# A change to a kernel

A Trainium2 kernel in raw Bass. Each change is traced through the code before it is run; then its result is given, and at the end why.

## The inputs

The reference program's inputs, by name, type and shape:

~~~text
L0_attn_x: float32 [8, 512, 128]
L0_attn_proj_mat: float32 [8, 128]
L0_attn_Wq: float32 [128, 128]
L0_attn_bq: float32 [128]
L0_attn_Wk: float32 [128, 128]
L0_attn_bk: float32 [128]
L0_attn_Wv: float32 [128, 128]
L0_attn_bv: float32 [128]
L0_attn_Wo: float32 [128, 128]
L0_attn_bo: float32 [128]
L0_ffn_W1: float32 [8, 128, 512]
L0_ffn_b1: float32 [8, 512]
L0_ffn_W2: float32 [8, 512, 128]
L0_ffn_b2: float32 [8, 128]
L0_ffn_Wr: float32 [128, 8]
L0_ffn_br: float32 [8]
~~~

## The kernel

This version passes the check below. Parts that the changes do not touch are left out, as marked.

~~~python
import math
from contextlib import ExitStack
import concourse.bass as bass
from concourse import mybir
F32 = mybir.dt.float32
U32 = mybir.dt.uint32
BF16 = mybir.dt.bfloat16
F16 = mybir.dt.float16
ALU = mybir.AluOpType
ACT = mybir.ActivationFunctionType
AX = mybir.AxisListType
P = 128
BATCH, LEN = 8, 512
LT = LEN // P
TILES = BATCH * LT
HEADS, DH = 16, 8
HG = 4
G = HEADS // HG
PADH = P // G
FEAT = 128
SPL = 3
PADW = PADH + DH
STK = SPL * SPL * DH
EXP, HID, HT = 8, 512, 4
UC = 1024
UNITS = 2 * HG * G * LEN // UC
HALF = UNITS // 2
# ... lines 28 to 34 stand in the diff
MAGIC = 12582912.0
TWO_PI = 6.2831850051879883
EPS = 1e-5
KV_SCALE = 1.0 / FEAT
MAGIC_LAST = 0.5 - 1.0 / 256
TOPK = 2
ROWS = BATCH * LEN
REGION = ROWS + P
XW = P + 3
N_TILES = 72
UNROLL = 8
RING_X = UNROLL
QUAD = UNROLL // 2
# ... lines 48 to 51 left out
W_RING = 4
EARLY_TILES = 40
EARLY_BATCHES = 6
BIAS_E = EXP // 2
# ... lines 56 to 61 left out
def build(nc, x, proj, Wq, bq, Wk, bk, Wv, bv, Wo, bo, W1, b1, W2, b2, Wr, br,
          c_ident, c_negi, c_mask, c_iota, c_base, c_tile, c_tri, c_tok, c_pad, out):
    parts_dram = nc.dram_tensor("parts_dram", [BATCH, 2, SPL, P, LEN], BF16).ap()
# ... lines 65 to 69 left out
    with ctx:
        def sb(name, shape, dt=F32):
            return ctx.enter_context(nc.sbuf_tensor(name, shape, dt))
        def sem(name):
            return ctx.enter_context(nc.semaphore(name))
        ident = sb("ident", [P, P])
# ... lines 76 to 93 left out
        wr_s = sb("wr_s", [P, EXP])
        br_bc = sb("br_bc", [P, EXP])
        iota = sb("iota", [P, EXP])
# ... lines 97 to 102 stand in the diff
        pad_rows = sb("pad_rows", [P, XW])
        rows_s = sb("rows_s", [P, LT, XW])
        ends_u = sb("ends_u", [P, EXP], U32)
# ... lines 106 to 161 left out
        assert free_at[0] >= BATCH * TOPK * LEN
        tflat = qk_f[:, :, :].rearrange("p s n -> p (s n)")
        table_at = [0]
# ... lines 165 to 177 stand in the diff
        mv_f = take(BATCH * LT * 2).rearrange("p (r t n) -> p r t n", r=BATCH, t=LT)
        rstd_f = take(BATCH * LT).rearrange("p (r t) -> p r t", r=BATCH)
        shift_f = take(BATCH * LT).rearrange("p (r t) -> p r t", r=BATCH)
        ang = ctx.enter_context(nc.psum_tensor("ang", [P, 3, UC], F32))
        misc = ctx.enter_context(nc.psum_tensor("misc", [P, 2, 512], F32))
        banks = [ang[:, i // 2, (i % 2) * 512:(i % 2) * 512 + 512] for i in range(6)] + \
                [misc[:, i, :] for i in range(2)]
# ... lines 185 to 187 left out
        s = {n: sem(n) for n in (
            "k_in", "qv_in", "bias_in", "proj_in", "negi_in", "late_in", "wload", "xload", "xin_in", "v_zero", "consts",
            "raw_T", "raw_ev", "pad_ok", "setup", "sel_0", "sel_ok", "sel_mm", "sel_ev",
            "angles", "rounded", "reduced", "sines", "sq_v", "sq_p",
            "xT_mm", "xT_ev", "q_mm", "q_ev", "k_mm", "k_ev", "v_mm", "v_ev", "split", "parts_out",
# ... lines 193 to 200 stand in the diff
            "held",
        )}
        stk_in = [[sem(f"stk_in{side}{g}") for g in range(HG)] for side in range(2)]
# ... lines 204 to 207 left out
        def wait(eng, name, per, b, off):
            sm = s[name] if isinstance(name, str) else name
            if isinstance(b, int):
                if per * b + off > 0:
                    eng.wait_ge(sm, per * b + off)
            else:
                eng.wait_ge(sm, b * per + off)
# ... lines 215 to 223 left out
                eng.wait_ge(s["xb_p"], n + 1 - on_dve)
        def back(i, r, n):
            return (i, r - n) if r >= n else (i - 1, r - n + UNROLL)
# ... lines 227 to 232 stand in the diff
            last = N_TILES // UNROLL
            for i in range(last + 1):
                steps(i, i == 0, i == last)
        def entries(engine, table, i, most):
            cols = table[0:1, i * UNROLL:(i + 1) * UNROLL] if isinstance(i, int) \
                else table[0:1, bass.ds(i * UNROLL, UNROLL)]
            return nc.values_load_multi_w_load_instructions(cols, engines=[engine], min_val=0, max_val=most)[1]
# ... lines 240 to 242 left out
        def split(eng, b, side):
# ... lines 244 to 247 left out
            eng.tensor_tensor(f, f, p[:, 0, :], ALU.subtract).then_inc(s["split"], 1)
            hold(eng, "split", 6, b, n + 1)
            eng.tensor_copy(p[:, 1, :], f).then_inc(s["split"], 1)
            wait(eng, "split", 6, b, n + 2)
            eng.tensor_tensor(p[:, 2, :], f, p[:, 1, :], ALU.subtract).then_inc(s["split"], 1)
        def add_bo(eng, b):
# ... lines 254 to 256 left out
            eng.tensor_tensor(xb, xb, over(bo_bc[:, :].unsqueeze(1), [P, LT, P]), ALU.add).then_inc(s["bo_ok"], 1)
        @block.sync
        def _(sp):
            sp.dma_start(w_raw[:, 0, :], Wk).then_inc(s["k_in"], 16)
            sp.dma_start(w_raw[:, 1, :], Wq).then_inc(s["qv_in"], 16)
            sp.dma_start(pr[:, 0, :], proj.unsqueeze(0).broadcast_to([SPL * SPL, DH, FEAT])).then_inc(s["proj_in"], 16)
# ... lines 263 to 266 left out
            ):
                sp.dma_start(dst, src).then_inc(s["late_in"], 16)
            def stack(b):
                def write(side):
                    hold(sp, "split", 6, b, 3 * side + 3)
                    dst = parts_dram[b, side].rearrange("i r n -> r i n")
                    sp.dma_start(dst, parts[:, side, :, :]).then_inc(s["parts_out"], 16)
                    hold(sp, "parts_out", 32, b, 16 * side + 16)
                def read(side, hg):
                    hold(sp, "angles", UNITS, b, HALF * side + 2 * hg + 2 - UNITS)
                    rows = parts_dram[b, side].rearrange("i (d h) n -> (i d) (h n)", d=DH)
                    src = rows[:, hg * G * LEN:(hg + 1) * G * LEN]
                    for j in range(SPL):
                        sp.dma_start(stk[j * SPL * DH:(j + 1) * SPL * DH, side, hg, :, :].rearrange("p g n -> p (g n)"),
                                     src).then_inc(stk_in[side][hg], 16)
# ... lines 282 to 291 left out
            for t in range(BATCH):
                sp.dma_start(x_all[:, t * LT:(t + 1) * LT, :], x_rows[t]).then_inc(s["xload"], 16)
            sp.dma_start(wr_s[:, :], Wr).then_inc(s["wload"], 16)
# ... lines 295 to 300 stand in the diff
            for q in range(LT):
                sp.dma_start(rows_s[q * P // LT:(q + 1) * P // LT, :, P:P + 2], own[q]).then_inc(s["wload"], 16)
            def load_second(lo, hi):
                for x_e in range(lo, hi):
                    sp.dma_start(experts[:, x_e, AT_W2:AT_B2].rearrange("p (j d) -> p j d", j=HT),
                                 W2[x_e].rearrange("(j p) d -> p j d", p=P)).then_inc(s["w2_in"], 16)
            def load_first(lo, hi):
                sp.dma_start(experts[:, lo:hi, 0:HID], W1[lo:hi].rearrange("e d h -> d e h")).then_inc(s["w1_in"], 16)
            for b in range(1, BATCH - 1):
# ... lines 310 to 315 left out
                if b == 3:
                    sp.dma_start(experts[:, :, AT_B2:AT_B1], b2.unsqueeze(0).broadcast_to([P, EXP, P]))\
                        .then_inc(s["b2_in"], 16)
            stack(BATCH - 1)
            sp.dma_start(routed_dram[EXP * REGION:EXP * REGION + P, :], pad_rows[:, :]).then_inc(s["pads_in"], 16)
            sp.wait_ge(s["tab_ok"], 2)
            rows = entries(mybir.EngineType.SP, tab_row, 0, (EXP + 1) * REGION - P)
            sp.wait_ge(s["scattered"], 16 * TOPK * LT * EARLY_BATCHES)
# ... lines 324 to 332 left out
            for i in range(1, N_TILES // UNROLL):
                if i == EARLY_TILES // UNROLL:
                    sp.wait_ge(s["pads_at"], 1)
                    ends = nc.values_load_multi_w_load_instructions(
# ... lines 337 to 342 left out
                rows = entries(mybir.EngineType.SP, tab_row, i, (EXP + 1) * REGION - P)
# ... lines 344 to 356 left out
        def _(pe):
# ... lines 358 to 361 left out
            def x_T(b, *free):
# ... lines 363 to 365 left out
                for t in range(LT):
                    mm = pe.transpose(misc[:, 0, t * P:(t + 1) * P], x_in[:, t, :], ident[:, :])
# ... lines 368 to 373 left out
            def v_product(b, bank, *free):
                wait(pe, *free)
                for t in range(LT):
                    mm = pe.matmul(misc[:, bank, t * P:(t + 1) * P], xT[:, t * P:(t + 1) * P], wT[:, 2, :],
# ... lines 378 to 381 left out
            for i in (1, 2):
                mm = pe.transpose(raw_bank[1][:, (i - 1) * P:i * P], w_raw[:, i, :], ident[:, :])
# ... lines 384 to 429 left out
            def reduce_turns(b, ph, u):
                wait(pe, "rounded", UNITS, b, u + 1)
                for t in range(2):
                    mm = pe.matmul(ang[:, slot(ph, u), t * 512:(t + 1) * 512], negi[:, :],
                                   turns[:, u % 2, t * 512:(t + 1) * 512], start=False, stop=True,
                                   skip_group_check=True)
# ... lines 436 to 439 left out
            def kv_product(b, u, *free):
# ... lines 441 to 445 left out
                for t in range(2):
                    for g in range(G):
                        at = (t * G + g) * FEAT
                        mm = pe.matmul(misc[32 * g:32 * g + 32, 0, 0:2 * FEAT].rearrange("p (a m) -> p a m", a=2),
# ... lines 450 to 452 left out
                                       skip_group_check=True)
                mm.then_inc(s["kvT_mm"], 1)
            def kv_turn(b):
# ... lines 456 to 459 left out
                for t in range(LT):
                    mm = pe.matmul(o[:, P:2 * P], minus_2[:, :], dense(v_pad[:, t, :, :]),
# ... lines 462 to 467 left out
            def out_product(b, hg, a, *free):
# ... lines 469 to 473 left out
                if hg == 0 and a == 0:
                    wait(pe, "kv_ev", 1, b, 1)
                    wait(pe, *free)
                for g in range(G):
                    mm = pe.matmul(misc[32 * g:32 * g + 32, 1, :], kv_pad[:, a, g, hg * PADH:(hg + 1) * PADH],
                                   feats[:, 2 * hg + g // 2, a, (g % 2) * LEN:(g % 2 + 1) * LEN],
                                   start=(hg == 0 and a == 0), stop=(hg == HG - 1 and a == 1),
                                   skip_group_check=True)
                if a == 1:
                    mm.then_inc(s["out_mm"], 1)
            def wo_product(b):
                wait(pe, "out_ev", 1, b, 1)
                for t in range(LT):
                    mm = pe.matmul(misc[:, 1, t * P:(t + 1) * P], outT[:, t * P:(t + 1) * P], woT[:, :],
                                   start=True, stop=True)
                mm.then_inc(s["wo_mm"], 1)
            def rows_T(b, *free):
                wait(pe, "xn_ok", 1, b, 1)
                wait(pe, *free)
                for t in range(LT):
                    mm = pe.transpose(misc[:, 1, t * P:(t + 1) * P], rows_s[:, t, 0:P], ident[:, :])
                mm.then_inc(s["xr_mm"], 1)
            def logits(b, *free):
                wait(pe, "xr_ev", 1, b, 1)
                wait(pe, *free)
                for t in range(LT):
                    mm = pe.matmul(misc[:, 1, t * EXP:(t + 1) * EXP], xr_T[:, t * P:(t + 1) * P], wr_s[:, :],
                                   start=True, stop=True)
                mm.then_inc(s["lg_mm"], 1)
            def ranks(b, *free):
                wait(pe, "picked", 1, b, 1)
                wait(pe, *free)
                o = misc[:, 1, :]
                n = LT * EXP
                pe.matmul(o[:, 0:n], tri[:, :], picks[:, :], start=True, stop=False, skip_group_check=True)
                for t in range(1, LT):
                    pe.matmul(o[:, t * EXP:n], ones_b[:, :], picks[:, 0:n - t * EXP],
                              start=False, stop=False, skip_group_check=True)
                for t in range(LT):
# ... lines 513 to 518 stand in the diff
                wait(pe, *free)
                for x_e in range(h * BIAS_E, (h + 1) * BIAS_E):
                    at = (x_e % BIAS_E) * P
                    for j in range(HT):
                        b1_col = b1_s[:, x_e * HT + j:x_e * HT + j + 1]
                        mm = pe.matmul(misc[32 * j:32 * j + 32, 0, at:at + P], b1_col.broadcast_to([P, 32]),
                                       experts[:, x_e, AT_W2 + j * P:AT_W2 + (j + 1) * P],
                                       start=True, stop=True, skip_group_check=True)
                mm.then_inc(s["bp_mm"], 1)
            def bias_final(h, *free):
                pe.wait_ge(s["bp_ev"], h + 1)
                wait(pe, *free)
                pe.matmul(misc[:, 1, :], part_32[:, :].broadcast_to([P, P]), bias_part[h], start=True, stop=True)\
                    .then_inc(s["b2_mm"], 1)
            def body(b, ph):
                first = isinstance(b, int) and b == 0
                last = isinstance(b, int) and b == BATCH - 1
                for u in range(UNITS):
# ... lines 537 to 541 left out
                    if last and u == 0:
                        bias_partial(0, "v_ev", 1, b, 1)
                    if u == 1 and not last:
# ... lines 545 to 553 left out
                    if last and u in (6, 7):
                        bias_final(u - 6, *(("y_ok", 1, b, 0) if u == 6 else ("b2_ok", 1, 0, 1)))
                    if last and u == 2:
                        bias_partial(1, "bp_ev", 1, 0, 1)
                    for step in (k for k, at in enumerate(KV_LAST if last else KV_STEP) if at == u):
                        kv_product(b, step, *(("raw_ev", 1, b, 3) if first else ("bp_ev", 1, 0, 2) if last
# ... lines 560 to 562 left out
                    if u == 6 and not last:
                        project(0, 1, b + 1, *(("v_ev", 1, b, 1) if first else ("y_ok", 1, b, 0)))
                    if u == 7 and not last:
                        project(1, 1, b + 1, "k_ev", 1, b, 2)
                    if u == 8 and not first:
# ... lines 568 to 573 stand in the diff
                            ranks(b - 1, "lg_ok", 1, b, 0)
                    if u == 13:
                        out_product(b, 0, 0, *(("q_ev", 1, b, 2) if first else ("based", 1, b, 0)))
# ... lines 577 to 580 left out
                    if u == 15:
                        out_product(b, 1, 1)
                        if not last:
# ... lines 584 to 591 left out
            def x_turn(i, r):
# ... lines 593 to 596 left out
                pe.transpose(xT_bank[r % 2][:, 0:P], xg[:, r % RING_X, 0:P], ident[:, :]).then_inc(s["xT_t"], 1)
            def first_layer(i, r):
# ... lines 599 to 603 left out
                for j in range(HT):
                    mm = pe.matmul(h_bank[r % 2][:, j * P:(j + 1) * P], w_now[:, r % W_RING, j * P:(j + 1) * P],
                                   xgT[:, r % 2, :], start=True, stop=True)
                mm.then_inc(s["h_t"], 1)
            def second_layer(i, r):
                wait(pe, "h_e", UNROLL, i, r + 1)
                wait(pe, "y_e", UNROLL, i, r - 1)
                for j in range(HT):
                    mm = pe.matmul(y_bank[r % 2][:, 0:P], hidT[:, r % 2, j * P:(j + 1) * P],
                                   w_now[:, r % W_RING, AT_W2 + j * P:AT_W2 + (j + 1) * P],
                                   start=(j == 0), stop=(j == HT - 1))
                mm.then_inc(s["y_t"], 1)
            def steps(i, head, tail):
                for r in range(UNROLL):
# ... lines 618 to 622 left out
                    if n == 11:
                        rows_T(e - 1, "y_ok", 1, e, 0)
                    if n == 14:
# ... lines 626 to 631 stand in the diff
                                         and i == N_TILES // UNROLL - 1):
                        x_turn(i, r + 2)
            reduce_turns(e, e % RING, -1)
# ... lines 635 to 640 left out
            tile_steps(steps)
        @block.scalar
        def _(act):
            def out_evac(b):
# ... lines 645 to 647 left out
                act.activation(outT[:, :], misc[:, 1, :], ACT.Identity, bias=c_sum[:, :]).then_inc(s["out_ev"], 1)
            def proj_evac(b, side, bank):
                wait(act, "kq"[side] + "_mm", 1, b, 1)
                wait(act, "split", 6, b, 3 * side - 3)
                wait(act, "parts_out", 32, b, 16 * side - 16)
                act.activation(parts[:, side, 0, :], misc[:, bank, :], ACT.Identity,
                               bias=bqk_t[:, side:side + 1], scale=TURN)
                act.activation(qk_f[:, side, :], misc[:, bank, :], ACT.Identity,
                               bias=bqk_t[:, side:side + 1], scale=TURN).then_inc(s["kq"[side] + "_ev"], 1)
# ... lines 657 to 666 left out
            def rows_evac(b):
                wait(act, "xr_mm", 1, b, 1)
                act.activation(xr_T[:, :], misc[:, 1, :], ACT.Copy).then_inc(s["xr_ev"], 1)
# ... lines 670 to 674 left out
            def normalize(b):
                wait(act, "ln_shift", 1, b, 1)
                wait(act, "scattered", 16 * TOPK * LT, b, 0)
                for t in range(LT):
                    ins = act.activation(rows_s[:, t, 0:P], y[:, t, :], ACT.Identity,
                                         bias=shift[:, t:t + 1], scale=rstd[:, t:t + 1])
# ... lines 681 to 694 left out
            for half in range(2):
                at = slice(half * LEN // 2, (half + 1) * LEN // 2)
                act.activation(stk[:, 0, 0, :, at], sel_out[0:STK, :, at], ACT.Copy).then_inc(s["sel_ev"], 1)
            def body(b, ph):
                first = isinstance(b, int) and b == 0
                last = isinstance(b, int) and b == BATCH - 1
# ... lines 701 to 765 left out
        def _(dve):
# ... lines 767 to 800 left out
            def chain(ins):
                n_set[0] += 1
                ins.then_inc(s["setup"], 1)
                dve.wait_ge(s["setup"], n_set[0])
# ... lines 805 to 859 left out
            def statistics(b):
                wait(dve, "y_ok", 1, b, 1)
                for t in range(LT):
                    ins = dve.bn_stats(stats[:, t, :], y[:, t, :])
                ins.then_inc(s["ln_stat"], 1)
            def moments(b):
                hold(dve, "ln_stat", 1, b, 1)
                for t in range(LT):
                    ins = dve.bn_aggr(mv[:, t, :], stats[:, t, :])
# ... lines 869 to 872 left out
                                  over(br_bc[:, :].unsqueeze(1), tile8), ALU.add).then_inc(s["lg_ok"], 1)
            def largest(b):
                hold(dve, "lg_ok", 1, b, 1)
                for t in range(LT):
                    ins = dve.max(top8[:, t, :], lg[:, t, :])
                ins.then_inc(s["top_ok"], 1)
            def which(b):
                hold(dve, "top_ok", 1, b, 1)
                for t in range(LT):
                    ins = dve.max_index(idx8[:, t, :], top8[:, t, :], lg[:, t, :])
                ins.then_inc(s["idx_ok"], 1)
            n_picks = LT * EXP
            def take_ranks(b):
                wait(dve, "rk_mm", 1, b, 1)
                wait(dve, "based", 1, b, 0)
                dve.tensor_tensor(slot_m[:, :, :], misc[:, 1, 0:n_picks].rearrange("p (t e) -> p t e", e=EXP),
                                  over(base[:, :].unsqueeze(1), tile8), ALU.add).then_inc(s["slot_ok"], 1)
            def move_base(b):
                wait(dve, "slot_ok", 1, b, 1)
                dve.tensor_tensor(base[:, :], misc[:, 1, n_picks:n_picks + EXP], base[:, :], ALU.add)\
                    .then_inc(s["based"], 1)
            def slot_numbers(b):
                wait(dve, "slotk_ok", 1, b, 1)
                with nc.allow_low_precision(reason="one whole number among zeros, kept exactly"):
                    dve.tensor_reduce(slots[:, :, :], slot_k[:, :, :, :], AX.X, ALU.add).then_inc(s["slots_ok"], 1)
            def residual(b):
                wait(dve, "wo_mm", 1, b, 1)
                dve.wait_ge(s["bo_ok"], BATCH)
                dve.wait_ge(s["wload"], 16 * N_WLOADS)
                xb = x_all[:, b * LT:(b + 1) * LT, :] if isinstance(b, int) else x_all[:, bass.ds(b * LT, LT), :]
                dve.tensor_tensor(y[:, :, :], misc[:, 1, :].rearrange("p (t d) -> p t d", t=LT), xb, ALU.add)\
                    .then_inc(s["y_ok"], 1)
            def wo_evac():
                dve.wait_ge(s["raw_T"], 3)
                b1_T = misc[:, 0, P:P + EXP * HT]
                dve.tensor_copy(b1_s[:, :], b1_T)
                dve.tensor_scalar(experts[:, :, AT_B1:WROW], b1_T.rearrange("p (e j) -> p e j", e=EXP), -1.0, None,
                                  ALU.mult).then_inc(s["b1_ok"], 1)
                dve.tensor_copy(woT[:, :], misc[:, 0, 0:P]).then_inc(s["raw_ev"], 1)
            def bias_add(h):
                dve.wait_ge(s["b2_mm"], h + 1)
                dve.wait_ge(s["b2_in"], 16)
                b2_h = experts[:, h * BIAS_E:(h + 1) * BIAS_E, AT_B2:AT_B1]
                dve.tensor_tensor(b2_h, misc[:, 1, :].rearrange("p (e d) -> p e d", e=BIAS_E), b2_h, ALU.add)\
                    .then_inc(s["b2_ok"], 1)
            n_rt = [0]
            def rchain(ins):
# ... lines 920 to 970 stand in the diff
            def body(b, ph):
                first = isinstance(b, int) and b == 0
                last = isinstance(b, int) and b == BATCH - 1
                for u in range(UNITS):
                    for step, piece in (() if first else BEFORE_ROUND):
                        if u == step:
                            piece(b - 1)
                    for step, piece in (LAST_ROUND if last else ()):
                        if u == step:
                            piece(u - LAST_ROUND[0][0])
# ... lines 981 to 983 left out
                    for step, piece in (() if first else AFTER_ROUND):
                        if u == step:
                            piece(b - 1)
                    if u == 14:
                        c_evac(b)
                    if not (first and u < 2):
                        square(b, u - 2)
# ... lines 991 to 996 stand in the diff
                        late_setup()
                        dve.wait_ge(s["v_zero"], 2)
# ... lines 999 to 1006 left out
                    if u == 15 and not last:
                        v_evac(b + 1, 0)
            sequences(body)
            e = BATCH
            square(e, -2)
# ... lines 1012 to 1018 stand in the diff
                dve.tensor_copy(xgT[:, r % 2, :], xT_bank[r % 2][:, 0:P]).then_inc(s["xT_e"], 1)
            def relu(i, r):
                wait(dve, "h_t", UNROLL, i, r + 1)
                wait(dve, "y_t", UNROLL, i, r - 1)
                cube = [P, HT, P]
                dve.tensor_tensor(hidT[:, r % 2, :].rearrange("p (j n) -> p j n", j=HT),
                                  h_bank[r % 2].rearrange("p (j n) -> p j n", j=HT),
                                  over(w_now[:, r % W_RING, AT_B1:WROW].unsqueeze(2), cube), ALU.max)\
                    .then_inc(s["h_e"], 1)
            def targets(i, q):
                at = slice(q * QUAD, (q + 1) * QUAD)
                now = 2 * QUAD * i + q * QUAD
                cols = (lambda v: v[:, now:now + QUAD].unsqueeze(2)) if isinstance(now, int) \
                    else (lambda v: v[:, bass.ds(now, QUAD)].unsqueeze(2))
# ... lines 1033 to 1035 left out
                dve.tensor_tensor(first_pick[:, at, :], xg[:, at, P:P + 1], cols(e_w), ALU.is_equal)
                dve.scalar_tensor_tensor(out=spare[:, at, :], in0=xg[:, at, P:P + 1], scalar=0.0, in1=cols(spare_f),
                                         op0=ALU.is_lt, op1=ALU.mult).then_inc(s["pick1"], 1)
                wait(dve, "pick1", TOPK, i, q + 1)
                dve.scalar_tensor_tensor(out=gap[:, at, :], in0=first_pick[:, at, :], scalar=-0.5,
                                         in1=xg[:, at, P + 2:XW], op0=ALU.add, op1=ALU.mult).then_inc(s["gap_ok"], 1)
                wait(dve, "gap_ok", TOPK, i, q + 1)
                dve.scalar_tensor_tensor(out=first_pick[:, at, :], in0=first_pick[:, at, :], scalar=-float(ROWS),
# ... lines 1044 to 1048 left out
            def output(i, r):
                wait(dve, "y_t", UNROLL, i, r + 1)
                wait(dve, "xbg_ok", UNROLL, i, r + 1)
# ... lines 1052 to 1061 left out
            def steps(i, head, tail):
# ... lines 1063 to 1089 left out
            for n in range(BATCH):
                dve.wait_ge(y_in_sem[n], 32)
                dve.tensor_tensor(y_back[:, n, 0, :, :], y_back[:, n, 0, :, :], y_back[:, n, 1, :, :], ALU.add)\
                    .then_inc(s["sum2"], 1)
                dve.wait_ge(s["sum2"], n + 1)
                for t in range(LT):
                    ins = dve.bn_stats(stats_f[:, n, t, :], y_back[:, n, 0, t, :])
                ins.then_inc(s["fin_stat"], 1)
                dve.wait_ge(s["fin_stat"], n + 1)
                for t in range(LT):
                    ins = dve.bn_aggr(mv_f[:, n, t, :], stats_f[:, n, t, :])
                ins.then_inc(s["fin_aggr"], 1)
        @block.gpsimd
        def _(pool):
            pool.memset(v_pad[:, :, :, :], 0.0).then_inc(s["v_zero"], 1)
            pool.memset(kv_pad[:, :, :, :], 0.0).then_inc(s["v_zero"], 1)
            def square(b, u):
# ... lines 1107 to 1110 left out
                pool.tensor_tensor(f, f, f, ALU.mult).then_inc(s["sq_p"], 1)
            def rsqrt(per, n, base):
                wait(pool, "ln_aggr", per, n, base + 1)
                pool.tensor_tensor(rstd[:, :], mv[:, :, 1], eps_t[:, :], ALU.add).then_inc(s["ln_eps"], 1)
                wait(pool, "ln_eps", per, n, base + 1)
                pool.tensor_tensor(shift[:, :], zero_t[:, :], mv[:, :, 0], ALU.subtract)
# ... lines 1117 to 1169 stand in the diff
                for u in range(UNITS):
                    if not (first and u < 2):
# ... lines 1172 to 1180 stand in the diff
                        add_bo(pool, u - 9)
                    if b == 1 and u == 0:
                        add_bo(pool, BATCH - 1)
# ... lines 1184 to 1189 left out
            def chosen(b):
# ... lines 1191 to 1193 left out
                for k in range(TOPK):
                    ins = pool.tensor_tensor(hot[:, k, :, :], over(iota[:, :].unsqueeze(1), tile8),
                                             over(pick_no[:, :, k:k + 1], tile8), ALU.subtract)
                ins.then_inc(s["off_ok"], 1)
# ... lines 1198 to 1200 left out
                pool.tensor_tensor(picks[:, :], hot[:, 0, :, :].rearrange("p t e -> p (t e)"),
                                   hot[:, 1, :, :].rearrange("p t e -> p (t e)"), ALU.add).then_inc(s["picked"], 1)
                pool.tensor_tensor(rows_s[:, :, P + 2:XW], top8[:, :, 0:1], top8[:, :, 1:2], ALU.subtract)
                pool.tensor_copy(rows_s[:, :, P:P + 1], pick_no[:, :, 0:1])
                pool.tensor_scalar(rows_s[:, :, P + 1:P + 2], rows_s[:, :, P + 1:P + 2], float(LEN), None, ALU.add)\
                    .then_inc(s["meta"], 1)
            def slots_of_picks(b):
                wait(pool, "slot_ok", 1, b, 1)
                for k in range(TOPK):
                    ins = pool.tensor_tensor(slot_k[:, k, :, :], hot[:, k, :, :], slot_m[:, :, :], ALU.mult)
                ins.then_inc(s["slotk_ok"], 1)
            def send_rows(b, k, tiles=range(LT)):
                hold(pool, "slots_ok", 1, b, 1)
                hold(pool, "meta", 1, b, 1)
                for t in tiles:
                    pool.indirect_dma_start(routed_dram, bass.IndirectOffsetOnAxis(slots[:, k, t:t + 1], 0),
                                            rows_s[:, t, :], None).then_inc(s["scattered"], 16)
# ... lines 1218 to 1226 left out
            def steps(i, head, tail):
# ... lines 1228 to 1289 left out
~~~

## The check

Each version is built for the chip and then run in the instruction-level simulator with its race detector on. The run must end, and the outputs must be finite and agree with the reference within bounds. A version can fail by a data race, a semaphore race, a deadlock, NaN or inf, wrong values, a read of memory that it has not written, or a refusal by the build. The simulator fills memory that was never written with NaN and refuses most reads of bytes that still belong to an earlier tile.

## Change 1, to the kernel above

~~~diff
--- before.py
+++ after.py
@@ -28,7 +28,7 @@
 RING = 3
 KV_STEP = [4, 5, 6, 7, 8, 9, 10, 11]
 KV_LAST = [5, 5, 6, 7, 8, 9, 10, 11]
-N_WLOADS = 12
+N_WLOADS = 13
 N_SETUP = 8
 POOL_SQ = (1, 3, 4, 6, 8, 10, 12)
 TURN = 1.0 / (2.0 * math.pi * math.sqrt(DH))
@@ -97,6 +97,7 @@
         base = sb("base", [P, EXP])
         base_0 = sb("base_0", [P, EXP])
         tile_no = sb("tile_no", [P, N_TILES])
+        tile_col = sb("tile_col", [P, 1])
         tri = sb("tri", [P, P], F16)
         ones_b = sb("ones_b", [P, P], F16)
         part_32 = sb("part_32", [P, 1])
@@ -165,13 +166,14 @@
         def cut(n):
             table_at[0] += n
             return tflat[:, table_at[0] - n:table_at[0]]
-        ended = cut(EARLY_TILES * EXP).rearrange("p (i e) -> p i e", i=EARLY_TILES)
-        tiles_f = cut(8 * EXP).rearrange("p (k e) -> p k e", k=8)
-        e_f, start_f, row_f = (cut(EARLY_TILES) for _ in range(3))
+        tiles_f = cut(12 * EXP).rearrange("p (k e) -> p k e", k=12)
+        used = cut(EXP + 1)
+        cols = cut(6)
         e_w, spare_f = (cut(N_TILES) for _ in range(2))
-        tree = cut(EARLY_TILES * 4).rearrange("p (i k) -> p i k", i=EARLY_TILES)
         tab_row, tab_e = (cut(N_TILES).bitcast(U32) for _ in range(2))
-        cnt, full, cum_a, cum_b, used, whole, gain, first_at = (tiles_f[:, k, :] for k in range(8))
+        ones_e, floor_at, ceil_at, cnt, full, cum, ended, gone, whole, late, late_cum, gain = \
+            (tiles_f[:, k, :] for k in range(12))
+        e_col, start_col, from_col, at_col, row_col, spare_col = (cols[:, k:k + 1] for k in range(6))
         bias_part = (xT[:, :], x_in[:, :, :].rearrange("p t d -> p (t d)"))
         y_back = fflat[:, 0:BATCH * TOPK * LEN].rearrange("p (r k t d) -> p r k t d", r=BATCH, k=TOPK, t=LT)
         stats_f = take(BATCH * LT * 6).rearrange("p (r t n) -> p r t n", r=BATCH, t=LT)
@@ -193,8 +195,8 @@
             "kvT_mm", "kvT_ev", "kv_mm", "kv_ev", "c_mm", "c_ev", "out_mm", "out_ev", "wo_mm",
             "y_ok", "bo_ok", "ln_stat", "ln_aggr", "ln_eps", "ln_pow", "ln_shift", "xn_ok", "xr_mm", "xr_ev",
             "lg_mm", "lg_ok", "top_ok", "idx_ok", "no_ok", "off_ok", "hot_ok", "picked", "meta", "rk_mm", "slot_ok", "based",
-            "slotk_ok", "slots_ok", "scattered", "pads_at", "pads_in", "rt", "tab_ok",
-            "et", "et_half", "w1_in", "w2_in", "b1_in", "b2_in", "b1_mm", "b1_ok", "bp_mm", "bp_ev", "b2_mm", "b2_ok", "gap_ok", "gate_ok", "xbg_ok",
+            "slotk_ok", "slots_ok", "scattered", "pads_at", "pads_in", "rt", "cols_ok", "cols_mm", "tab_ok",
+            "w1_in", "w2_in", "b1_in", "b2_in", "b1_mm", "b1_ok", "bp_mm", "bp_ev", "b2_mm", "b2_ok", "gap_ok", "gate_ok", "xbg_ok",
             "xT_t", "xT_e", "h_t", "h_e", "y_t", "y_e", "w_ok", "xb_v", "xb_p", "pick1", "pick2", "y_at_ok",
             "sum2", "fin_stat", "fin_aggr", "fin_eps", "fin_rstd", "fin_shift", "stored",
             "fin_ok",
@@ -227,6 +229,7 @@
         def dense(pads):
             return pads.rearrange("p n (a w) -> p n a w", a=HG)[:, :, :, 0:DH]
         tile8 = [P, LT, EXP]
+        late_n = N_TILES - EARLY_TILES
         def over(v, shape):
             return v.broadcast_to(shape)
         def tile_steps(steps):
@@ -295,6 +298,7 @@
             sp.dma_start(br_bc[:, :], br.partition_broadcast(P)).then_inc(s["wload"], 16)
             for dst, src in ((iota[:, :], c_iota.partition_broadcast(P)), (base[:, :], c_base.partition_broadcast(P)),
                              (base_0[:, :], c_base.partition_broadcast(P)), (tile_no[:, :], c_tile.partition_broadcast(P)),
+                             (tile_col[0:N_TILES, :], c_tile.unsqueeze(1)),
                              (tri[:, :], c_tri), (pad_rows[:, :], c_pad)):
                 sp.dma_start(dst, src).then_inc(s["wload"], 16)
             own = c_tok.rearrange("(q t) s c -> s q t c", t=LT)
@@ -513,6 +517,12 @@
                     mm = pe.matmul(o[:, n:n + EXP], ones_b[:, :], picks[:, t * EXP:(t + 1) * EXP],
                                    start=False, stop=(t == LT - 1), skip_group_check=True)
                 mm.then_inc(s["rk_mm"], 1)
+            def table_turn(k, n, o):
+                pe.wait_ge(s["cols_ok"], k + 1)
+                for i, col in enumerate((e_col, row_col)):
+                    mm = pe.matmul(o[:, P + i * P:P + i * P + n], col[0:n, :].broadcast_to([n, P]), ident[0:n, 0:n],
+                                   start=True, stop=True, skip_group_check=True)
+                mm.then_inc(s["cols_mm"], 1)
             def bias_partial(h, *free):
                 pe.wait_ge(s["w2_in"], 16 * EXP)
                 pe.wait_ge(s["b1_ok"], 1)
@@ -568,6 +578,8 @@
                         rows_T(b - 1, *(("b2_ok", 1, 0, 2) if last else ("q_ev", 1, b, 2)))
                     if u == 9 and not first:
                         logits(b - 1, "xr_ev", 1, b, 0)
+                    if last and u == 9:
+                        table_turn(0, EARLY_TILES, misc[:, 1, :])
                     if u == 12:
                         kv_turn(b)
                         if not first:
@@ -626,6 +638,8 @@
                         logits(e - 1, "xr_ev", 1, e, 0)
                     if n == 22:
                         ranks(e - 1, "lg_ok", 1, e, 0)
+                    if n == 30:
+                        table_turn(1, late_n, misc[:, 0, :])
                     if not (head and r < 1) and not (tail and r > 0):
                         second_layer(*back(i, r, 1))
                     if not tail and not (r >= UNROLL - 2 and isinstance(i, int)
@@ -920,51 +934,64 @@
                 n_rt[0] += 1
                 ins.then_inc(s["rt"], 1)
                 dve.wait_ge(s["rt"], n_rt[0])
-            late_n = N_TILES - EARLY_TILES
-            def counted(bias):
-                rchain(dve.tensor_tensor(cnt, base[:, :], base_0[:, :], ALU.subtract))
-                rchain(dve.tensor_scalar(cnt, cnt, 1.0 / P, bias, ALU.mult, ALU.add))
-                rchain(dve.tensor_scalar(whole, cnt, MAGIC, -MAGIC, ALU.add, ALU.add))
-            def summed(src, a, b):
-                for dst, prev, d in ((a, src, 1), (b, a, 2), (a, b, 4)):
-                    dve.tensor_copy(dst[:, 0:d], prev[:, 0:d])
-                    rchain(dve.tensor_tensor(dst[:, d:EXP], prev[:, d:EXP], prev[:, 0:EXP - d], ALU.add))
-            def ended_by(n, ends):
-                cube = [P, n, EXP]
-                rchain(dve.tensor_tensor(ended[:, 0:n, :], over(tile_no[:, 0:n].unsqueeze(2), cube),
-                                         over(ends.unsqueeze(1), cube), ALU.is_ge))
-            def begun(n, steps):
-                cube = [P, n, EXP]
-                rchain(dve.tensor_reduce(e_f[:, 0:n], ended[:, 0:n, :], AX.X, ALU.add))
-                rchain(dve.tensor_tensor(ended[:, 0:n, :], ended[:, 0:n, :], over(steps.unsqueeze(1), cube), ALU.mult))
-                rchain(dve.tensor_reduce(start_f[:, 0:n], ended[:, 0:n, :], AX.X, ALU.add))
+            def early_counts():
+                dve.wait_ge(s["split"], 6 * BATCH)
+                dve.wait_ge(s["based"], EARLY_BATCHES)
+                dve.memset(ones_e, 1.0)
+                dve.memset(used, 0.0)
+                dve.tensor_scalar(ceil_at, base_0[:, :], -1.0 / P, MAGIC_LAST, ALU.mult, ALU.add)
+                rchain(dve.tensor_scalar(floor_at, base_0[:, :], -1.0 / P, -MAGIC_LAST, ALU.mult, ALU.add))
+                rchain(dve.scalar_tensor_tensor(out=cnt, in0=base[:, :], scalar=1.0 / P, in1=floor_at,
+                                                op0=ALU.mult, op1=ALU.add))
+                rchain(dve.tensor_scalar(full, cnt, MAGIC, -MAGIC, ALU.add, ALU.add))
+                rchain(dve.tensor_tensor_scan(cum, ones_e, full, 0.0, ALU.mult, ALU.add))
+            def place(n, sums, steps):
+                rchain(dve.tensor_scalar(ended[0:n, :], sums[0:n, :], tile_col[0:n, :], None, ALU.is_le, ALU.add,
+                                         accum_out=e_col[0:n, :]))
+                rchain(dve.scalar_tensor_tensor(out=gone[0:n, :], in0=ended[0:n, :], scalar=1.0, in1=steps[0:n, :],
+                                                op0=ALU.mult, op1=ALU.mult, accum_out=start_col[0:n, :]))
+            def early_places():
+                n = EARLY_TILES
+                place(n, cum, full)
+                rchain(dve.tensor_scalar(at_col[0:n, :], start_col[0:n, :], tile_col[0:n, :], -float(P),
+                                         ALU.subtract, ALU.mult))
+                dve.scalar_tensor_tensor(out=row_col[0:n, :], in0=e_col[0:n, :], scalar=float(REGION),
+                                         in1=at_col[0:n, :], op0=ALU.mult, op1=ALU.add).then_inc(s["cols_ok"], 1)
+            def take_table(k, at, n, o):
+                dve.wait_ge(s["cols_mm"], k + 1)
+                e_row, rows = (o[:, P + i * P:P + i * P + n] for i in range(2))
+                dve.tensor_scalar(tab_row[:, at:at + n], rows, float(EXP * REGION), None, ALU.min)
+                dve.tensor_scalar(tab_e[:, at:at + n], e_row, float(EXP - 1), None, ALU.min)
+                dve.tensor_scalar(e_w[:, at:at + n], e_row, float(EXP - 1), None, ALU.min).then_inc(s["tab_ok"], 2)
+            def early_table():
+                dve.tensor_scalar(spare_f, tile_no[:, :], float(P), None, ALU.mult)
+                take_table(0, 0, EARLY_TILES, misc[:, 1, :])
+            def early_used():
+                rchain(dve.tensor_tensor(gone, full, cum, ALU.subtract))
+                rchain(dve.tensor_scalar(gone, gone, float(EARLY_TILES), 0.0, ALU.add, ALU.max))
+                rchain(dve.tensor_tensor(used[:, 0:EXP], gone, full, ALU.min))
             def late_counts():
-                dve.wait_ge(s["tab_ok"], 2)
                 dve.wait_ge(s["based"], BATCH)
                 dve.tensor_copy(ends_u[:, :], base[:, :]).then_inc(s["pads_at"], 1)
-                counted(MAGIC_LAST)
-                rchain(dve.tensor_tensor(full, whole, used, ALU.subtract))
-                dve.tensor_copy(gain[:, EXP - 1:EXP], whole[:, EXP - 1:EXP])
-                rchain(dve.tensor_tensor(gain[:, 0:EXP - 1], whole[:, 0:EXP - 1], used[:, 1:EXP], ALU.subtract))
-                summed(full, cum_a, cum_b)
-            def late_ends():
-                ended_by(late_n, cum_a)
-                rchain(dve.tensor_scalar(first_at, used, float(P), None, ALU.mult))
-            def late_starts():
-                begun(late_n, gain)
+                rchain(dve.scalar_tensor_tensor(out=cnt, in0=base[:, :], scalar=1.0 / P, in1=ceil_at,
+                                                op0=ALU.mult, op1=ALU.add))
+                rchain(dve.tensor_scalar(whole, cnt, MAGIC, -MAGIC, ALU.add, ALU.add))
+                dve.tensor_tensor(gain, whole, used[:, 1:EXP + 1], ALU.subtract)
+                rchain(dve.tensor_tensor(late, whole, used[:, 0:EXP], ALU.subtract))
+                rchain(dve.tensor_tensor_scan(late_cum, ones_e, late, 0.0, ALU.mult, ALU.add))
+            def late_places():
+                n = late_n
+                dve.wait_ge(s["cols_mm"], 1)
+                place(n, late_cum, gain)
+                dve.tensor_scalar(from_col[0:n, :], e_col[0:n, :], float(REGION), None, ALU.mult)
+                rchain(dve.scalar_tensor_tensor(out=at_col[0:n, :], in0=start_col[0:n, :], scalar=tile_col[0:n, :],
+                                                in1=used[0:n, 0:1], op0=ALU.subtract, op1=ALU.subtract))
+                dve.scalar_tensor_tensor(out=row_col[0:n, :], in0=at_col[0:n, :], scalar=-float(P),
+                                         in1=from_col[0:n, :], op0=ALU.mult, op1=ALU.add).then_inc(s["cols_ok"], 1)
             def late_table():
-                n = late_n
-                e_l, s_l, r_l, in_use = e_f[:, 0:n], start_f[:, 0:n], row_f[:, 0:n], ended[:, 0:n, 0]
-                rchain(dve.tensor_tensor(s_l, tile_no[:, 0:n], s_l, ALU.subtract))
-                rchain(dve.tensor_scalar(s_l, s_l, float(P), first_at[:, 0:1], ALU.mult, ALU.add))
-                rchain(dve.tensor_scalar(in_use, e_l, float(EXP), None, ALU.is_lt))
-                rchain(dve.tensor_tensor(s_l, s_l, in_use, ALU.mult))
-                rchain(dve.scalar_tensor_tensor(out=r_l, in0=e_l, scalar=float(REGION), in1=s_l,
-                                                op0=ALU.mult, op1=ALU.add))
-                rchain(dve.tensor_scalar(e_w[:, EARLY_TILES:N_TILES], e_l, float(EXP - 1), None, ALU.min))
-                dve.tensor_copy(tab_row[:, EARLY_TILES:N_TILES], r_l).then_inc(s["tab_ok"], 1)
-                dve.tensor_copy(tab_e[:, EARLY_TILES:N_TILES], e_w[:, EARLY_TILES:N_TILES]).then_inc(s["tab_ok"], 1)
+                take_table(1, EARLY_TILES, late_n, misc[:, 0, :])
             LAST_ROUND = ((7, bias_add), (8, bias_add))
+            EARLY_TABLE = ((5, early_counts), (7, early_places), (10, early_table))
             BEFORE_ROUND = ((6, moments), (10, take_logits), (13, move_base))
             AFTER_ROUND = ((5, residual), (10, largest))
             AFTER_SQUARE = ((5, statistics), (10, which), (12, take_ranks), (13, slot_numbers))
@@ -991,6 +1018,9 @@
                     for step, piece in (() if first else AFTER_SQUARE):
                         if u == step:
                             piece(b - 1)
+                    for step, piece in (EARLY_TABLE if last else ()):
+                        if u == step:
+                            piece()
                     if u == 1 and not last:
                         x_evac(b + 1)
                     if first and u == 1:
@@ -1012,7 +1042,7 @@
             square(e, -1)
             LAST_PIECES = ((1, residual), (2, statistics), (3, moments), (15, take_logits), (16, largest), (17, which),
                            (23, take_ranks), (24, move_base), (26, slot_numbers))
-            LATE_TABLE = ((27, late_counts), (29, late_ends), (31, late_starts), (32, late_table))
+            LATE_TABLE = ((7, early_used), (27, late_counts), (28, late_places), (31, late_table))
             def x_evac_tile(i, r):
                 wait(dve, "xT_t", UNROLL, i, r + 1)
                 wait(dve, "h_t", UNROLL, i, r - 1)
@@ -1117,53 +1147,6 @@
                 pool.tensor_tensor(rstd[:, :], rstd[:, :], half_t[:, :], ALU.pow).then_inc(s["ln_pow"], 1)
                 wait(pool, "ln_pow", per, n, base + 1)
                 pool.tensor_tensor(shift[:, :], shift[:, :], rstd[:, :], ALU.mult).then_inc(s["ln_shift"], 1)
-            n_et = [0]
-            def chain(ins):
-                n_et[0] += 1
-                ins.then_inc(s["et"], 1)
-                pool.wait_ge(s["et"], n_et[0])
-            def early_counts():
-                pool.wait_ge(s["split"], 6 * BATCH)
-                pool.wait_ge(s["based"], EARLY_BATCHES)
-                chain(pool.tensor_tensor(cnt, base[:, :], base_0[:, :], ALU.subtract))
-                chain(pool.tensor_scalar(cnt, cnt, 1.0 / P, -MAGIC_LAST, ALU.mult, ALU.add))
-                chain(pool.tensor_scalar(full, cnt, MAGIC, -MAGIC, ALU.add, ALU.add))
-            def early_sums():
-                for dst, prev, d in ((cum_a, full, 1), (cum_b, cum_a, 2), (cum_a, cum_b, 4)):
-                    pool.tensor_copy(dst[:, 0:d], prev[:, 0:d])
-                    chain(pool.tensor_tensor(dst[:, d:EXP], prev[:, d:EXP], prev[:, 0:EXP - d], ALU.add))
-            def early_ends():
-                n, cube = EARLY_TILES, [P, EARLY_TILES, EXP]
-                pool.tensor_scalar(used, cum_a, -float(n), 0.0, ALU.add, ALU.max)
-                chain(pool.tensor_tensor(ended[:, :, :], over(tile_no[:, 0:n].unsqueeze(2), cube),
-                                         over(cum_a.unsqueeze(1), cube), ALU.subtract))
-                chain(pool.tensor_scalar(ended[:, :, :], ended[:, :, :], 0.0, None, ALU.is_ge))
-                pool.tensor_tensor(used, full, used, ALU.subtract)
-                chain(pool.tensor_tensor(tree[:, :, 0:4], ended[:, :, 0:4], ended[:, :, 4:EXP], ALU.add))
-                chain(pool.tensor_tensor(ended[:, :, :], ended[:, :, :], over(full.unsqueeze(1), cube), ALU.mult))
-            def halved(dst):
-                pool.tensor_tensor(tree[:, :, 0:2], tree[:, :, 0:2], tree[:, :, 2:4], ALU.add)\
-                    .then_inc(s["et_half"], 1)
-                n_half[0] += 1
-                pool.wait_ge(s["et_half"], n_half[0])
-                chain(pool.tensor_tensor(dst.unsqueeze(2), tree[:, :, 0:1], tree[:, :, 1:2], ALU.add))
-            n_half = [0]
-            def early_starts():
-                halved(e_f)
-                pool.tensor_scalar(used, used, 0.0, None, ALU.max)
-                chain(pool.tensor_tensor(tree[:, :, 0:4], ended[:, :, 0:4], ended[:, :, 4:EXP], ALU.add))
-                halved(start_f)
-            def early_table():
-                n = EARLY_TILES
-                pool.tensor_scalar(row_f, e_f, float(REGION), None, ALU.mult)
-                pool.tensor_copy(e_w[:, 0:n], e_f)
-                pool.tensor_scalar(spare_f, tile_no[:, :], float(P), None, ALU.mult)
-                pool.tensor_copy(tab_e[:, 0:n], e_f)
-                chain(pool.tensor_tensor(start_f, tile_no[:, 0:n], start_f, ALU.subtract))
-                chain(pool.tensor_scalar(start_f, start_f, float(P), None, ALU.mult))
-                chain(pool.tensor_tensor(row_f, row_f, start_f, ALU.add))
-                pool.tensor_copy(tab_row[:, 0:n], row_f).then_inc(s["tab_ok"], 2)
-            EARLY_TABLE = ((5, early_counts), (6, early_sums), (8, early_ends), (9, early_starts), (10, early_table))
             def body(b, ph):
                 first = isinstance(b, int) and b == 0
                 last = isinstance(b, int) and b == BATCH - 1
@@ -1172,9 +1155,6 @@
                         square(b, u - 2)
                     if u == 6 and not first:
                         rsqrt(1, b - 1, 0)
-                    for step, piece in (EARLY_TABLE if last else ()):
-                        if u == step:
-                            piece()
                     if u in (7, 9) and not last:
                         split(pool, b + 1, (u - 7) // 2)
                     if first and u >= 11:
~~~

### Trace

1. Hunks in order.
 - `N_WLOADS` 12→13.
 - New `tile_col` [P,1] F32 in SBUF.
 - Table scratch in `tflat` is recut: `tiles_f` 12×8, `used` 9, `cols` 6, `e_w`, `spare_f`, `tab_row`, `tab_e`. `tree`, `row_f` and the big `ended` go.
 - Semaphores `et`, `et_half` out; `cols_ok`, `cols_mm` in.
 - `late_n` moves outward. One more `wload` DMA fills `tile_col[0:72]`.
 - PE gets `table_turn`, called at u=9 of the last sequence on `misc[:,1,:]` and at n=30 on `misc[:,0,:]`.
 - DVE gets `early_counts`, `early_places`, `early_table` (u=5, 7, 10), `early_used` (n=7) and rewritten late pieces (27, 28, 31).
 - Pool loses its early table and its `EARLY_TABLE` calls.

2. `wload` count. The printed loads are `wr_s`, `br_bc`, seven tuples (`iota`, `base`, `base_0`, `tile_no`, `tile_col`, `tri`, `pad_rows`) and four `own[q]`: 1+1+7+4 = 13. `dve.wait_ge(s["wload"], 16 * N_WLOADS)` asks for 208, the exact total. `residual` runs this wait on DVE long before sequence 7, so `tile_col` and `base_0` have landed before use.

3. Scratch. New cuts are 96+9+6+144+144 = 399 floats against 952 before, so the region shrinks. Is `qk_f` still live at u=5 of b=7? `dve.wait_ge(s["split"], 6 * BATCH)` asks for 48, all splits including b=7's, whose last use of `qk_f` is the third `split` subtract. No projection for b=8 is made. Closed.

4. Early counts. `move_base(b-1)` runs at u=13, so at b=7, u=5, `based` is exactly 6 and `base` covers batches 0 to 5. `floor_at` = -base_0/128 - 127/256; `base`/128 has 7 fractional bits and a magnitude near 264 at most, so the sum is exact in fp32. For k+127/128 the result is k+127/256 and rounds to k; for k it rounds to k. This is the old floor. The scan is state·1 + full: an inclusive sum.

5. Same-engine reads on DVE. The Trainium skill's VectorE page says DRAIN does not protect a read-after-write. `floor_at`→`cnt`→`full`→`cum` are each `rchain`ed. `ones_e`, `used` and `ceil_at` precede a chained instruction on a FIFO engine. `e_col`, `start_col` and `at_col` are chained before their readers. In `late_places`, `from_col` precedes the chained `at_col`. `gain` precedes chained `late`. Closed.

6. `place` values. `sums <= tile` equals the old `tile >= cum`; its sum is the expert number. `gone` = ended·steps, summed to the start. Early row = e·4224 + (start-tile)·(-128), the old formula. Six batches give 48 tiles' worth of picks, floors lose less than 8, so at least 40 full tiles exist (48 minus a loss under 8, whole) and e stays ≤7. The accumulation takes `ALU.add` with a None second scalar, and the scalar-tensor-tensor form is given no reduce op; the Trainium skill does not say how the builder picks it. A sum is the plain reading.

7. Late values. `gain`_e = whole_e - used_{e+1}, and `used[:, 8]` is the memset 0, matching the old special case. Row = e·4224 + 128·(tile - start + used_0), as before. For e=8 the old code zeroed the offset; now the total is at least 8·4224 = 33792 and `min` against `EXP * REGION` returns 33792. `e` is clamped to 7. `early_used`: min(full, max(0, 40-(cum-full))) equals the old clamp. Does ceiling hold? k+1/128+127/256 = k+129/256 rounds to k+1. Yes.

8. `table_turn` shapes. The stationary operand is [n,128] by a zero step, a form already used in `bias_partial`; moving `ident[0:n,0:n]`. Output [128,n] at columns 128 and 256, reaching 296 for n=40: inside one 512-column bank. Row j of the column arrives in column j on all partitions. Only rows 0:n are read, all written, so no NaN times zero. Integers up to roughly 2^16 times 1.0 stay whole.

9. `tab_ok`. Early +2, late +2: total 4, as before (2+1+1). The increment is on the last of three DVE writes, so `tab_row` and `tab_e` are done with it. SP's `wait_ge(tab_ok, 2)` holds. `e_w` is read by `targets` on DVE; later DVE self-waits (`slot_ok` in `move_base`, `pick1` in `targets`) stand between the early and late writes and the reads that need them. Closed.

10. Deadlock. PE u=9 needs `cols_ok`≥1 from DVE u=7; DVE u=10 needs `cols_mm`≥1 from PE u=9. PE n=30 needs `cols_ok`≥2 from DVE n=28, whose `based`≥8 comes from `move_base` at 24; DVE n=31 needs PE n=30. PE's `x_turn` for tile 30 is issued at step 28, so DVE can reach 28. No cycle shows. Late writes of `e_col` are held behind `cols_mm`≥1.

11. PSUM bank 1, early. PE runs `logits(6)` into columns 0:32, raises `lg_mm`, then `table_turn` writes 128:168 and 256:296 behind only `cols_ok`. DVE's `take_logits` at u=10 reads 0:32. Is that read ordered with the turn? No printed line orders them; `take_logits`'s wait is left out, but `table_turn` has no `lg_ok` wait. Likewise `ranks(6)` writes 0:40 after `picked`, which descends from `which` at u=10, issued before `early_table` reads 128:296. The bytes are disjoint in both pairs. The PSUM page says disjoint columns of one bank × quadrant still collide if simultaneous on the chip. So this is an exposure by bank, none by byte. It fails here only if the detector works per bank on these pairs.

12. Does a `start=True` hurt? `logits` is complete before the turn, and clearing bits leaves data. `ranks` with start clears bits only while table data waits to be read. `out_product` at u=13 rewrites the full bank, but waits `("based", 1, b, 0)`, i.e. 7, raised by `move_base` after `take_table` in DVE order. Data is safe.

13. Bank 0 late. The last sequence's bank-0 products end before the tile phase. Whether `xT_bank`, `h_bank` or `y_bank` include it is in lines left out; six banks of `ang` would suffice for those three pairs.

14. Pool removal. Its `chain` waits go with its instructions, and `rsqrt` keeps its own waits. No printed line still names `et`, `e_f`, `row_f` or `first_at`.

15. Weighing. Arithmetic, counts and self-waits all close. The riskiest access is the turn's write to bank 1 beside the logits read; the offset `P + i * P` keeps its bytes apart, and `based` closes the later overwrite. The bank-level overlap is possible, not certain, to be reported. The forecast is a pass, with a data race on bank 1 as the main alternative.

Verdict before the run: it passes the check (chance of passing: 62 in 100).

### Result

The version failed with a data race.

~~~text
PsumBankConflict: PSUM bank conflict (core 0): DVE READ(misc) and the earlier PE WRITE(misc) both use PSUM bank 7, partitions 0-31, and nothing orders them: the earlier instruction is PE instruction #1905 and engine DVE is only synchronized with PE instructions through #1903.
Prior Instruction I-4355 :  PE Matmult out=[dt.float32@misc_set+768:[[1024, 128], [1, 40]]] in=[dt.float32@ident_set:[[128, 40], [1, 40]], dt.float32@qk_f_set+109:[[1024, 40], [0, 128]]] start_tensor_calc=True stop_tensor_calc=True tile_size=(64, 128) tile_position=(0, 0)  update:S[cols_mm]++1
Current Instruction I-8748 : DVE TensorTensor wait:S[lg_mm]>=7 out=[dt.float32@lg_set:[[32, 128], [1, 32]]] in=[dt.float32@misc_set+512:[[1024, 128], [1, 32]], dt.float32@br_bc_set:[[8, 128], [0, 4], [1, 8]]] op=AluOpType.add  update:S[lg_ok]++1
~~~

## Trying a fix

Step 11 found both exposures. The message's PE write `misc_set+768` is `misc[:, 1, P + P:]`, the turn's second product; DVE's read at +512 is `take_logits(6)`, synchronized only through #1903. The turn needs `lg_ok` 7, and `ranks(6)` needs `tab_ok` 2 before overwriting the bank that `take_table` reads.

~~~diff
--- before.py
+++ after.py
@@ -579,9 +579,12 @@
                     if u == 9 and not first:
                         logits(b - 1, "xr_ev", 1, b, 0)
-                    if last and u == 9:
+                    if last and u == 10:
+                        wait(pe, "lg_ok", 1, b, 0)
                         table_turn(0, EARLY_TILES, misc[:, 1, :])
                     if u == 12:
                         kv_turn(b)
                         if not first:
+                            if last:
+                                pe.wait_ge(s["tab_ok"], 2)
                             ranks(b - 1, "lg_ok", 1, b, 0)
                     if u == 13:
~~~

Bank 1 now passes from `take_logits` to the turn, to `take_table`, to `ranks`, each by a counted wait. At u=10 DVE raises `lg_ok` before its round, and `early_table` comes later in that step, so no wait cycle appears. The late `tab_ok` increments follow `cols_mm` 2, after the new wait. Remaining risks are the late turn in bank 0, whose neighbours are partly unprinted, and the accumulator forms; a pass is likelier. Chance of passing: 77 in 100.

The patched version passed the check.

The run confirms that the simulator finds no conflict on bank 1 any more; the patched version was not run on a chip. The `lg_ok` wait cures the fault and gives up the turn's overlap with `take_logits`. The cause says `ranks(6)` "needs `tab_ok` 2"; no run shows this. That wait likely adds order already there: `reduce_turns` waits for `rounded`, and its left-out call before `ranks` would cover DVE's step 10. Neither hunk ran alone.

## Why change 1 failed

The deciding rule comes from the message and the PSUM page: two engines conflict by bank and quadrant, not by byte, so disjoint columns order nothing. Before the change, the last matmul of `logits` raised `lg_mm`, and no further write to bank 1 was printed before `ranks`, which waits for `picked` and `lg_ok`. The turn came after that increment and behind `cols_ok` alone.

A chip is exposed too: the PSUM page measures `PSUM_COLLISION` and wrong reads for TensorE-write against VectorE-read on one bank and quadrant, disjoint columns included, when they overlap in time. Not run on a chip.

The trace in hindsight. Step 11 reached the exact pair and cited the bank rule. Step 15 then ranked it below a pass, saying that `P + i * P` "keeps its bytes apart", and treated bank-level detection as doubtful. The page's rule says to guard by bank × quadrant, not by address. One deciding fact was printed beforehand: `lg_mm` is raised before the turn's matmuls. The wait of `take_logits` was left out of the print, but the product that it reads needs only that count.

Step 12 is sound about surviving data but answers a different question from simultaneous access. Step 11's second suspicion, `ranks` against the read in `early_table`, was never reported by a run. DVE issues `early_table` in step 10 and its rounding of unit 11 later. If PE reduces unit 11 before `ranks` at u=12, as the trailing `reduce_turns(e, e % RING, -1)` suggests, the wait for `rounded` already orders the two.

To carry over. When a matmul is added to a PSUM bank and quadrant already in use, look for a reader on another engine that an earlier semaphore releases; disjoint columns are no defence, so the new write must be ordered before that reader starts or after it ends.
